# A change to a kernel

A Trainium2 kernel in raw Bass. Each change is traced through the code before it is run; then its result is given, and at the end why.

## The inputs

From the reference program:

~~~python
kernel_name = 'mk_adaln_ffn_d2_seqx_r4_a1afc7'
~~~

The reference program's inputs, by name, type and shape:

~~~text
x: float32 [32, 64, 1024]
cond_128: float32 [32, 128]
fside_S_0: float32 [64]
L0_cond_weight: float32 [64, 16, 9]
L0_cond_c_weight: float32 [64, 128]
L0_ffn_weight: float32 [1024, 1024]
L0_ffn_bias: float32 [1024]
L0_ffn_lora_A: float32 [3, 16, 1024]
L0_ffn_lora_B: float32 [3, 1024, 16]
L0_ffn_lora_start_indices: int32 [4]
L1_cond_W0: float32 [128, 128]
L1_cond_b0: float32 [128]
L1_cond_W1: float32 [128, 128]
L1_cond_b1: float32 [128]
L1_cond_W2: float32 [128, 8]
L1_cond_b2: float32 [8]
L1_cond_weight: float32 [8, 64, 64, 1]
L1_cond_bias_k: float32 [8, 64]
L1_ffn_A: float32 [64, 16, 1024]
L1_ffn_B: float32 [64, 1024, 16]
L1_ffn_Wr: float32 [64, 1024]
~~~

## The kernel

This version passes the check below.

~~~python
from contextlib import ExitStack
import concourse.bass as bass
from concourse import mybir
F32 = mybir.dt.float32
F32R = mybir.dt.float32r
I32 = mybir.dt.int32
ALU = mybir.AluOpType
ACT = mybir.ActivationFunctionType
AX_X = mybir.AxisListType.X
P = 128
NB, C, L = 32, 64, 1024
GROUPS = 4
GB = NB // GROUPS
NT = GB * C // P
TOK = NT * P
CG, CI, TAPS = 4, 16, 9
PH = 8
Q = L // PH
NCH = L // P
HALF = 512
KR_E, RANK, TOPK = 64, 16, 16
LORA = 3 * 16
FIRST = (("ident", 128), ("cond", 32), ("c_weight", 64), ("fside", 1), ("frow", 64), ("b0", 1), ("b1", 1), ("w2", 8), ("b2", 8))
LATER = (("mix_b", 64), ("batch_row", 32), ("adapter", 1), ("one", 1), ("mix_w", 512))
LORA_LO = 64
LORA_M = LORA_LO + LORA
KC = 8
PIECES = 24
SLOTS = 3
RING = 24
LAG = 3
WARM_UP = 12
NEG = -3.0e38
def adaln_ffn_kernel(nc, conv_x, x, taps, pieces, first_consts, hidden_w, later_consts, lora_a, lora_b,
                     starts, wr, expand, spread, out):
    with ExitStack() as ctx:
        def sb(name, shape, dt=F32):
            return ctx.enter_context(nc.sbuf_tensor(name, shape, dt))
        def sem(name):
            return ctx.enter_context(nc.semaphore(name))
        raw = sb("raw", [P, SLOTS, L])
        piece_hi = sb("piece_hi", [P, SLOTS, L], F32R)
        piece_lo = sb("piece_lo", [P, SLOTS, L], F32R)
        x1 = sb("x1", [P, NT, L])
        conv_in = sb("conv_in", [P, GB, CG, Q + 1])
        u_hi = sb("u_hi", [P, NCH, TOK], F32R)
        u_lo = sb("u_lo", [P, NCH, TOK], F32R)
        v_hi = sb("v_hi", [P, NCH, TOK], F32R)
        v_lo = sb("v_lo", [P, NCH, TOK], F32R)
        ring = sb("ring", [P, SLOTS, TOK])
        toep = sb("toep", [P, CG, 2, P])
        ones = sb("ones", [P, P])
        cond_bc = sb("cond_bc", [P, NB, C])
        mixb_bc = sb("mixb_bc", [P, NB, C])
        agg = sb("agg", [P, NT, C])
        agg_part = sb("agg_part", [P, NT, C])
        blockdiag = sb("blockdiag", [P, NT, P])
        expand_r = sb("expand_r", [P, L], F32R)
        lora_a_r = sb("lora_a_r", [P, PH, LORA_M], F32R)
        lora_m1 = sb("lora_m1", [P, L], F32R)
        lora_m2 = sb("lora_m2", [P, L], F32R)
        wr_r = sb("wr_r", [P, NCH, P], F32R)
        lora_h = sb("lora_h", [P, TOK])
        lora_s1 = sb("lora_s1", [P, TOK], F32R)
        lora_s2 = sb("lora_s2", [P, TOK], F32R)
        lora_mask = sb("lora_mask", [P, NB])
        score_t = sb("score_t", [P, TOK])
        top = sb("top", [P, NT, 16])
        left = sb("left", [P, 2, NT, KR_E])
        expd = sb("expd", [P, NT, KR_E])
        gate = sb("gate", [P, NT, KR_E])
        stat = sb("stat", [P, 3, NT])
        gate_r = sb("gate_r", [P, TOK], F32R)
        gate_x = sb("gate_x", [P, 2, TOK])
        consts1 = sb("consts1", [P, sum(w for _, w in FIRST)])
        consts2 = sb("consts2", [P, sum(w for _, w in LATER)])
        starts_i = sb("starts_i", [P, 4], I32)
        starts_f = sb("starts_f", [P, 4])
        hid = sb("hid", [P, 2, NB])
        ctx_t = sb("ctx_t", [P, GB])
        biases = sb("biases", [NB, 2, C])
        att = sb("att", [NB, 3, KC])
        attstat = sb("attstat", [NB, 3])
        att_t = sb("att_t", [P, NB])
        att_pair = sb("att_pair", [P, NB // 2, KC])
        def columns(tile, names, name):
            at = 0
            for n, w in names:
                if n == name:
                    return tile[:, at:at + w]
                at += w
        ident, cond_t, cw_t, fs, frow, b0s, b1s, w2s, b2s = (columns(consts1, FIRST, n) for n, _ in FIRST)
        mixb, brow, acol, ecol, mixw = (columns(consts2, LATER, n) for n, _ in LATER)
        mixw = mixw.rearrange("p (k c) -> p k c", c=C)
        lora_a_raw = score_t[:, 0:PH * LORA].rearrange("p (k m) -> p k m", m=LORA)
        wr_raw = blockdiag[:, :, :].rearrange("p t n -> p (t n)").rearrange("p (k m) -> p k m", m=KR_E)
        w0s = gate[:, 0:2, :].rearrange("p t e -> p (t e)")
        w1s = gate[:, 2:4, :].rearrange("p t e -> p (t e)")
        hidden_stage = gate[:, :, :].rearrange("p t e -> p (t e)")
        att_diag = expd[:, :, :].rearrange("p t e -> p (t e)").rearrange("p (b k) -> p b k", k=KC)
        reached = left[:, 0, 0:2, :].rearrange("p t e -> p (t e)").rearrange("p (n b) -> p n b", b=NB)
        count = left[:, 0, 2, :].rearrange("p (n b) -> p n b", b=NB)
        expand_stage, lora_b_stage = x1[:, 0, :], x1[:, 1, :]
        diag = x1[0:C, 2, 0:GB * C].rearrange("p (b c) -> p b c", b=GB)
        banks = [ctx.enter_context(nc.psum_tensor(f"bank{i}", [P, HALF], F32)) for i in range(8)]
        s_first = sem("s_first")
        s_hidden_w = sem("s_hidden_w")
        s_taps = [sem(f"s_taps{cg}") for cg in range(CG)]
        s_later = sem("s_later")
        s_starts = sem("s_starts")
        s_lora_a = sem("s_lora_a")
        s_lora_b = sem("s_lora_b")
        s_wr = sem("s_wr")
        s_expand = sem("s_expand")
        s_ones = sem("s_ones")
        s_p_ctx = sem("s_p_ctx")
        s_p_hid = sem("s_p_hid")
        s_p_logit = sem("s_p_logit")
        s_p_ctx_bc = sem("s_p_ctx_bc")
        s_p_att = sem("s_p_att")
        s_hid = sem("s_hid")
        s_att_exp = sem("s_att_exp")
        s_ctx_bc = sem("s_ctx_bc")
        s_out_ctx = sem("s_out_ctx")
        s_out_mixb = sem("s_out_mixb")
        s_rest_bc = sem("s_rest_bc")
        s_mixb_bc = sem("s_mixb_bc")
        s_const_hi = sem("s_const_hi")
        s_ctx = sem("s_ctx")
        s_att = sem("s_att")
        s_mixb = sem("s_mixb")
        s_adapter = sem("s_adapter")
        s_const_lo = sem("s_const_lo")
        s_agg = sem("s_agg")
        s_raw = [sem(f"s_raw{i}") for i in range(SLOTS)]
        s_piece_hi = sem("s_piece_hi")
        s_piece_lo = sem("s_piece_lo")
        s_piece_used = sem("s_piece_used")
        s_convin = [sem(f"s_convin{t}") for t in range(NT)]
        s_x = sem("s_x")
        s_conv = sem("s_conv")
        s_lora_h = sem("s_lora_h")
        s_lora_masked = sem("s_lora_masked")
        s_lora_s = sem("s_lora_s")
        s_lora_lo = sem("s_lora_lo")
        s_ffn = sem("s_ffn")
        s_fin = sem("s_fin")
        s_x1 = sem("s_x1")
        s_bd = sem("s_bd")
        s_mix = sem("s_mix")
        s_ring = sem("s_ring")
        s_hi = sem("s_hi")
        s_lo = sem("s_lo")
        s_score = sem("s_score")
        s_score_t = sem("s_score_t")
        s_score_n = sem("s_score_n")
        s_topk = sem("s_topk")
        s_exp = sem("s_exp")
        s_recip = sem("s_recip")
        s_settled = sem("s_settled")
        s_gate = sem("s_gate")
        s_gate_t = sem("s_gate_t")
        s_gate_hi = sem("s_gate_hi")
        s_gate_lo = sem("s_gate_lo")
        s_spread = sem("s_spread")
        s_gate_x = sem("s_gate_x")
        s_h = sem("s_h")
        s_out = sem("s_out")
        s_stored = sem("s_stored")
        def raw_landed(eng, g, n):
            eng.wait_ge(s_raw[n % SLOTS], g * (16 * PIECES // SLOTS) + 16 * (n // SLOTS + 1))
        def u_conv(u, b):
            return u[:, :, b * C:(b + 1) * C].rearrange("p j (g o) -> p g j o", g=CG)
        def ring_conv(item):
            return ring[:, item % SLOTS, :].rearrange("p (g j o) -> p g j o", g=CG, j=PH)
        def load_taps(eng, cg):
            tap, ci = CI, taps.shape[2] * CI
            windows = bass.AP(taps.tensor, taps.offset + cg * CI * ci, [[tap, PH], [ci, CI], [1, 2 * P]])
            eng.dma_start(toep[:, cg].rearrange("r h n -> r (h n)"), windows).then_inc(s_taps[cg], 16)
        def settled(eng):
            eng.sem_inc(s_settled, 1)
        CONV0, MIX0, H0 = 0, 8, 16
        block = ctx.enter_context(nc.Block())
        @block.sync
        def _(sp):
            def load_piece(n):
                sp.dma_start(raw[:, n % SLOTS, :], pieces[n % PIECES]).then_inc(s_raw[n % SLOTS], 16)
            def load_conv_in(g, t):
                sp.dma_start(conv_in[:, 2 * t:2 * t + 2].rearrange("p b g q -> p (b g q)"),
                             conv_x[bass.ds(g, 1), t].rearrange("a p n -> (a p) n")).then_inc(s_convin[t], 16)
            def load_x(g, t):
                sp.dma_start(x1[:, t, :], x[bass.ds(g, 1), t].rearrange("a p n -> (a p) n")).then_inc(s_x, 16)
            load_conv_in(0, 0)
            load_taps(sp, 1)
            load_taps(sp, 3)
            sp.dma_start(hidden_stage, hidden_w).then_inc(s_hidden_w, 16)
            load_conv_in(0, 1)
            load_conv_in(0, 2)
            load_piece(0)
            load_conv_in(0, 3)
            sp.dma_start(starts_i[:, :], starts.to_broadcast([P, 4])).then_inc(s_starts, 16)
            load_piece(1)
            sp.dma_start(consts2[:, :], later_consts).then_inc(s_later, 16)
            sp.dma_start(lora_a_raw, lora_a).then_inc(s_lora_a, 16)
            load_piece(2)
            sp.dma_start(lora_b_stage, lora_b).then_inc(s_lora_b, 16)
            sp.dma_start(wr_raw, wr).then_inc(s_wr, 16)
            sp.dma_start(expand_stage, expand).then_inc(s_expand, 16)
            def group(g, first, last):
                for n in range(PIECES):
                    sp.wait_ge(s_piece_lo, g * PIECES + n + 1)
                    load_piece(n + SLOTS)
                    if n == 1 and first:
                        sp.wait_ge(s_const_hi, 5)
                        sp.wait_ge(s_const_lo, 3)
                        sp.wait_ge(s_p_ctx_bc, 1)
                        for t in range(NT):
                            load_x(0, t)
                    if n == 1 and not last:
                        sp.wait_ge(s_conv, g * GB + GB)
                        for t in range(NT):
                            load_conv_in(g + 1, t)
                    if n == 21:
                        store_half(g, 0)
                store_half(g, 1)
                if not last:
                    sp.wait_ge(s_stored, g * (16 * 2 * NT) + 16 * 2 * NT)
                    for t in range(NT):
                        load_x(g + 1, t)
            def store_half(g, h):
                for t in range(NT):
                    sp.wait_ge(s_out, g * 8 + 8 + h * NT + t + 1)
                    sp.dma_start(out[bass.ds(g, 1), t, :, h * HALF:(h + 1) * HALF].rearrange("a p n -> (a p) n"),
                                 x1[:, t, h * HALF:(h + 1) * HALF]).then_inc(s_stored, 16)
            group(0, True, False)
            with sp.Fori(1, GROUPS - 1) as g:
                group(g, False, False)
            group(GROUPS - 1, False, True)
            sp.wait_ge(s_stored, 16 * 2 * NT * GROUPS)
            for n in range(SLOTS):
                sp.wait_ge(s_raw[n], 16 * (GROUPS * PIECES // SLOTS + 1))
        @block.gpsimd
        def _(pool):
            pool.memset(ones[:, :], 1.0).then_inc(s_ones, 1)
            pool.memset(lora_a_r[:, :, :].bitcast(F32), 0.0).then_inc(s_ones, 1)
            pool.memset(lora_s2[:, :].bitcast(F32), 0.0).then_inc(s_ones, 1)
            pool.wait_ge(s_ones, 3)
            pool.memset(lora_s2[96:P, :].bitcast(F32), 1.0).then_inc(s_ones, 1)
            pool.wait_ge(s_ones, 4)
            def adapters():
                step = 0
                def then(ins, wait=True):
                    nonlocal step
                    ins.then_inc(s_adapter, 1)
                    step += 1
                    if wait:
                        pool.wait_ge(s_adapter, step)
                pool.wait_ge(s_later, 16)
                pool.wait_ge(s_starts, 16)
                then(pool.tensor_copy(starts_f[:, :], starts_i[:, :]))
                for n in range(4):
                    then(pool.tensor_scalar(reached[:, n, :], brow, starts_f[:, n:n + 1], None, ALU.is_ge), n == 3)
                low, high, least = count[:, 0, :], count[:, 1, :], lora_mask[:, :]
                then(pool.tensor_scalar(low, reached[:, 0, :], -1.0, 2.0, ALU.mult, ALU.add))
                then(pool.tensor_tensor(low, low, reached[:, 1, :], ALU.mult))
                then(pool.tensor_tensor(low, low, reached[:, 0, :], ALU.add))
                then(pool.tensor_tensor(high, reached[:, 3, :], low, ALU.subtract), False)
                then(pool.tensor_scalar(least, reached[:, 2, :], 3.0, None, ALU.mult))
                then(pool.tensor_tensor(high, high, reached[:, 2, :], ALU.mult))
                then(pool.tensor_tensor(high, high, least, ALU.add))
                then(pool.tensor_tensor(high, high, low, ALU.add))
                then(pool.tensor_scalar(lora_mask[:, :], high, 2.0, acol, ALU.subtract, ALU.is_equal))
            def mix_weights(g):
                at = slice(g * NT, (g + 1) * NT)
                step = g * (2 * KC - 1)
                for k in range(KC):
                    weight = att_pair[:, at, k:k + 1].to_broadcast([P, NT, C])
                    matrix = mixw[:, k:k + 1, :].to_broadcast([P, NT, C])
                    if k == 0:
                        pool.tensor_tensor(agg[:, :, :], weight, matrix, ALU.mult).then_inc(s_agg, 1)
                    else:
                        pool.tensor_tensor(agg_part[:, :, :], weight, matrix, ALU.mult).then_inc(s_agg, 1)
                        pool.wait_ge(s_agg, step + 2 * k)
                        pool.tensor_tensor(agg[:, :, :], agg[:, :, :], agg_part[:, :, :], ALU.add).then_inc(s_agg, 1)
                        pool.wait_ge(s_agg, step + 2 * k + 1)
            def onto_diagonal():
                for b in range(2):
                    rows = slice(b * C, (b + 1) * C)
                    pool.tensor_copy(blockdiag[rows, :, rows], agg[rows, :, :]).then_inc(s_bd, 1)
            adapters()
            pool.wait_ge(s_att, 4)
            mix_weights(0)
            pool.wait_ge(s_const_lo, 3)
            pool.memset(blockdiag[:, :, :], 0.0).then_inc(s_ones, 1)
            pool.wait_ge(s_ones, 5)
            for g in range(GROUPS):
                pool.wait_ge(s_conv, g * GB + 1)
                onto_diagonal()
                if g < GROUPS - 1:
                    pool.wait_ge(s_ffn, g * 8 + 1)
                    pool.wait_ge(s_bd, 2 * g + 2)
                    mix_weights(g + 1)
        @block.scalar
        def _(act):
            load_taps(act, 0)
            load_taps(act, 2)
            act.dma_start(consts1[:, :], first_consts).then_inc(s_first, 16)
            def hidden(n):
                act.wait_ge(s_p_hid, n + 1)
                if n == 0:
                    act.wait_ge(s_first, 16)
                act.activation(hid[:, n, :], banks[0][:, 0:NB], ACT.Gelu, bias=(b0s, b1s)[n]).then_inc(s_hid, 1)
            def spread_first():
                act.wait_ge(s_p_ctx_bc, 1)
                act.activation(cond_bc[:, 0:GB, :].rearrange("p b c -> p (b c)"), banks[1][:, :],
                               ACT.Copy).then_inc(s_ctx_bc, 1)
            def biases_out(n, ready, step, done):
                act.wait_ge(ready, step)
                act.dma_start(spread[n:n + 1, :].rearrange("a (b c) -> (a b) c", c=C), biases[:, n, :]).then_inc(done, 16)
            def biases_spread(n, to, b0, landed, done):
                act.wait_ge(landed, 16)
                act.dma_start(to[:, b0:, :].rearrange("p b c -> p (b c)"),
                              spread[n:n + 1, b0 * C:].to_broadcast([P, (NB - b0) * C])).then_inc(done, 16)
            def logits_exp():
                act.wait_ge(s_att, 1)
                act.activation(att[:, 0, :], banks[2][0:NB, 0:KC], ACT.Exp, bias=attstat[:, 0:1],
                               accum_out=attstat[:, 1:2]).then_inc(s_att_exp, 1)
            def const_hi(n):
                if n != 2:
                    act.wait_ge((s_lora_a, s_lora_b, None, s_wr, s_expand)[n], 16)
                if n == 0:
                    act.wait_ge(s_ones, 4)
                to, of = ((lora_a_r[:, :, 0:LORA], lora_a_raw), (lora_m1[:, :], lora_b_stage),
                          (lora_m2[0:LORA_LO, :], x1[0:LORA_LO, 1, :]), (wr_r[:, :, 0:KR_E], wr_raw),
                          (expand_r[:, :], expand_stage))[n]
                act.activation(to, of, ACT.Copy).then_inc(s_const_hi, 1)
            def first_after_conv(b):
                if b == 0:
                    hidden(1)
                if b == 2:
                    biases_out(0, s_ctx, 3, s_out_ctx)
                if b == 3:
                    split_piece(0, 0)
                if b == 4:
                    split_piece(0, 1)
                if b == 5:
                    const_hi(0)
                    logits_exp()
                if b == 6:
                    split_piece(0, 2)
            def split_piece(g, n):
                raw_landed(act, g, n)
                act.activation(piece_hi[:, n % SLOTS, :], raw[:, n % SLOTS, :], ACT.Copy).then_inc(s_piece_hi, 1)
            def next_piece(g, n):
                if 8 <= n < 16:
                    act.wait_ge(s_h, g * NCH + n - 7)
                elif n in (19, 23):
                    act.wait_ge(s_fin, g * 8 + n - 15)
                else:
                    act.wait_ge(s_piece_used, g * 14 + (n if n < 8 else n - 8 - (n > 19)) + 1)
                split_piece(g, n + SLOTS)
            def split_hi(g, item, to, of):
                act.wait_ge(s_ring, g * RING + item + 1)
                act.activation(to, of, ACT.Copy).then_inc(s_hi, 1)
            def group(g, first):
                if first:
                    hidden(0)
                    spread_first()
                for b in range(GB):
                    split_hi(g, CONV0 + b, u_conv(u_hi, b), ring_conv(CONV0 + b))
                    if first:
                        first_after_conv(b)
                if first:
                    for n in range(1, 4):
                        const_hi(n)
                next_piece(g, 0)
                if first:
                    const_hi(4)
                next_piece(g, 1)
                if first:
                    biases_out(1, s_mixb, 3, s_out_mixb)
                    biases_spread(0, cond_bc, GB, s_out_ctx, s_rest_bc)
                act.wait_ge(s_lora_masked, g + 1)
                act.activation(lora_s1[0:LORA_M, :], lora_h[0:LORA_M, :], ACT.Identity,
                               bias=ecol[0:LORA_M, 0:1]).then_inc(s_lora_s, 1)
                act.activation(lora_s2[LORA_LO:LORA_M, :], lora_h[0:LORA, :], ACT.Copy).then_inc(s_lora_s, 1)
                for n in range(2, 8):
                    next_piece(g, n)
                    if first and n == 2:
                        biases_spread(1, mixb_bc, 0, s_out_mixb, s_mixb_bc)
                for c in range(NCH):
                    split_hi(g, MIX0 + c, v_hi[:, c, :], ring[:, (MIX0 + c) % SLOTS, :])
                act.wait_ge(s_score, g + 1)
                act.activation(score_t[:, :], banks[4][:, :], ACT.Copy).then_inc(s_score_t, 1)
                next_piece(g, 8)
                act.wait_ge(s_topk, 7 * g + 3)
                for t in range(NT):
                    act.activation(expd[:, t, :], left[:, 1, t, :], ACT.Exp,
                                   bias=stat[:, 0, t:t + 1]).then_inc(s_exp, 1)
                next_piece(g, 9)
                act.wait_ge(s_gate_t, g + 1)
                act.activation(gate_r[0:KR_E, :], banks[6][0:KR_E, :], ACT.Copy).then_inc(s_gate_hi, 1)
                next_piece(g, 10)
                def spread(c):
                    act.wait_ge(s_spread, g * NCH + c + 1)
                    if c >= 2:
                        act.wait_ge(s_ring, g * RING + H0 + c - 1)
                    act.activation(gate_x[:, c % 2, :], banks[(7, 5)[c % 2]][:, :], ACT.Copy).then_inc(s_gate_x, 1)
                for c in range(0, NCH, 2):
                    spread(c)
                    spread(c + 1)
                    for k in (c, c + 1):
                        split_hi(g, H0 + k, u_hi[:, k, :], ring[:, (H0 + k) % SLOTS, :])
                        if k != c or c == NCH - 2:
                            next_piece(g, 11 + c // 2 + (k == NCH - 1))
                for n in range(16, PIECES):
                    next_piece(g, n)
            group(0, True)
            with act.Fori(1, GROUPS) as g:
                group(g, False)
        @block.vector
        def _(dve):
            dve.wait_ge(s_ones, 4)
            dve.sem_inc(s_out, 8)
            def context():
                dve.wait_ge(s_first, 16)
                dve.wait_ge(s_p_ctx, 1)
                dve.tensor_scalar(ctx_t[0:C, :], banks[3][0:C, 0:GB], fs[0:C], None, ALU.add).then_inc(s_ctx, 1)
                dve.wait_ge(s_ctx, 1)
                dve.tensor_tensor(diag, ident[0:C, None, 0:C].to_broadcast([C, GB, C]),
                                  ctx_t[0:C, :, None].to_broadcast([C, GB, C]), ALU.mult).then_inc(s_ctx, 1)
            def rest_of_context():
                dve.wait_ge(s_p_ctx, 2)
                dve.tensor_copy(biases[:, 0, :], banks[2][0:NB, 0:C]).then_inc(s_ctx, 1)
            def softmax_max():
                dve.wait_ge(s_p_logit, 1)
                dve.tensor_reduce(attstat[:, 0:1], banks[2][0:NB, 0:KC], AX_X, ALU.max, negate=True).then_inc(s_att, 1)
            def softmax():
                dve.wait_ge(s_att_exp, 1)
                dve.reciprocal(attstat[:, 2:3], attstat[:, 1:2]).then_inc(s_att, 1)
                dve.wait_ge(s_att, 2)
                dve.tensor_scalar(att[:, 1, :], att[:, 0, :], attstat[:, 2:3], None, ALU.mult).then_inc(s_att, 1)
                dve.wait_ge(s_att, 3)
                dve.tensor_tensor(att_diag[0:NB], ident[0:NB, 0:NB, None].to_broadcast([NB, NB, KC]),
                                  att[:, 1, None, :].to_broadcast([NB, NB, KC]), ALU.mult).then_inc(s_mixb, 1)
            def mix_weights():
                dve.wait_ge(s_p_att, 1)
                dve.tensor_copy(att_t[0:KC, :], banks[6][0:KC, 0:NB]).then_inc(s_mixb, 1)
                dve.wait_ge(s_p_att, 2)
                both = banks[5][:, 0:NB * KC].rearrange("p (t b k) -> p t b k", b=2, k=KC)
                dve.tensor_copy(att_pair[0:C], both[0:C, :, 0, :])
                dve.tensor_copy(att_pair[C:P], both[C:P, :, 1, :]).then_inc(s_att, 1)
            def mix_bias():
                dve.wait_ge(s_p_att, 3)
                dve.tensor_copy(biases[:, 1, :], banks[4][0:NB, 0:C]).then_inc(s_mixb, 1)
            def const_lo(n):
                dve.wait_ge(s_const_hi, (1, 2, 4)[n])
                to, of, hi = ((lora_a_r[:, :, LORA_LO:LORA_M], lora_a_raw, lora_a_r[:, :, 0:LORA]),
                              (lora_m2[LORA_LO:P, :], x1[LORA_LO:P, 1, :], lora_m1[LORA_LO:P, :]),
                              (wr_r[:, :, KR_E:P], wr_raw, wr_r[:, :, 0:KR_E]))[n]
                dve.tensor_tensor(to, of, hi.bitcast(F32), ALU.subtract).then_inc(s_const_lo, 1)
            def first_after_conv(b):
                if b == 1:
                    rest_of_context()
                if b == 4:
                    split_piece(0, 0)
                if b == 5:
                    softmax_max()
                if b == 6:
                    split_piece(0, 1)
                if b == 7:
                    softmax()
            def first_in_ffn0():
                split_piece(0, 2)
                const_lo(0)
                mix_weights()
                const_lo(1)
                const_lo(2)
                split_piece(0, SLOTS)
                mix_bias()
                split_piece(0, SLOTS + 1)
                dve.wait_ge(s_adapter, 14)
            def split_piece(g, n):
                dve.wait_ge(s_piece_hi, g * PIECES + n + 1)
                dve.tensor_tensor(piece_lo[:, n % SLOTS, :], raw[:, n % SLOTS, :],
                                  piece_hi[:, n % SLOTS, :].bitcast(F32), ALU.subtract).then_inc(s_piece_lo, 1)
            def ring_free(g, item):
                dve.wait_ge(s_lo, g * RING + item + 1)
            def split_lo(g, item, to, of, hi):
                dve.wait_ge(s_hi, g * RING + item + 1)
                dve.tensor_tensor(to, of, hi, ALU.subtract).then_inc(s_lo, 1)
            dve.sem_inc(s_lo, SLOTS)
            def group(g, first):
                def conv_lo(b):
                    split_lo(g, CONV0 + b, u_conv(u_lo, b), ring_conv(CONV0 + b), u_conv(u_hi, b).bitcast(F32))
                for b in range(GB):
                    if first and b == 0:
                        context()
                    dve.wait_ge(s_conv, g * GB + b + 1)
                    if b == 0:
                        dve.wait_ge(s_ctx_bc, 1)
                    ring_free(g, CONV0 + b)
                    bias = cond_bc[:, bass.ds(g * GB + b, 1), :].rearrange("p a (g o) -> p (a g) o", g=CG)
                    dve.tensor_tensor(ring_conv(CONV0 + b),
                                      banks[4 + b % 4][:, :].rearrange("p (g j o) -> p g j o", g=CG, j=PH),
                                      bias[:, :, None, :].to_broadcast([P, CG, PH, CI]), ALU.add).then_inc(s_ring, 1)
                    if b:
                        conv_lo(b - 1)
                    if first:
                        first_after_conv(b)
                conv_lo(GB - 1)
                if first:
                    first_in_ffn0()
                else:
                    split_piece(g, SLOTS)
                    split_piece(g, SLOTS + 1)
                dve.wait_ge(s_lora_h, g + 1)
                mask = lora_mask[0:LORA_M, bass.ds(g * GB, GB)]
                dve.tensor_tensor(lora_h[0:LORA_M, :].rearrange("p (b c) -> p b c", b=GB),
                                  banks[4][0:LORA_M, :].rearrange("p (b c) -> p b c", b=GB),
                                  mask[:, :, None].to_broadcast([LORA_M, GB, C]), ALU.mult).then_inc(s_lora_masked, 1)
                dve.wait_ge(s_lora_s, 2 * g + 1)
                dve.wait_ge(s_lora_masked, g + 1)
                dve.tensor_tensor(lora_s2[0:LORA, :], lora_h[0:LORA, :], lora_s1[0:LORA, :].bitcast(F32),
                                  ALU.subtract).then_inc(s_lora_lo, 1)
                split_piece(g, 5)
                dve.wait_ge(s_x, g * (16 * NT) + 16 * NT)
                for h in range(2):
                    for t in range(NT):
                        dve.wait_ge(s_ffn, g * 8 + h * NT + t + 1)
                        half = x1[:, t, h * HALF:(h + 1) * HALF]
                        dve.tensor_tensor(half, half, banks[4 * h + t][:, :], ALU.add).then_inc(s_x1, 1)
                    for n in ((6, 7, 8, 9), ())[h]:
                        split_piece(g, n)
                if first:
                    dve.wait_ge(s_mixb_bc, 16)
                def mix_lo(c):
                    split_lo(g, MIX0 + c, v_lo[:, c, :], ring[:, (MIX0 + c) % SLOTS, :], v_hi[:, c, :].bitcast(F32))
                for c in range(NCH):
                    dve.wait_ge(s_mix, g * NCH + c + 1)
                    ring_free(g, MIX0 + c)
                    bias = mixb_bc[:, bass.ds(g * GB, GB), :].rearrange("p b c -> p (b c)")
                    dve.tensor_tensor(ring[:, (MIX0 + c) % SLOTS, :], banks[1 + c % 3][:, :], bias,
                                      ALU.add).then_inc(s_ring, 1)
                    if c >= 1:
                        mix_lo(c - 1)
                mix_lo(NCH - 1)
                split_piece(g, 10)
                dve.wait_ge(s_score_n, g + 1)
                scores = left[:, 1, :, :]
                dve.tensor_reduce(scores.rearrange("p t e -> p (t e)"),
                                  banks[5][:, :].rearrange("p (t a e) -> p t e a", t=NT, a=2), AX_X,
                                  ALU.add).then_inc(s_topk, 1)
                dve.wait_ge(s_topk, 7 * g + 1)
                settled(dve)
                for t in range(NT):
                    last = dve.max(top[:, t, 0:8], scores[:, t, :])
                last.then_inc(s_topk, 1)
                dve.wait_ge(s_topk, 7 * g + 2)
                dve.tensor_scalar(stat[:, 0, :], top[:, :, 0:1].rearrange("p t a -> p (t a)"), -1.0, None,
                                  ALU.mult).then_inc(s_topk, 1)
                settled(dve)
                for t in range(NT):
                    last = dve.match_replace(left[:, 0, t, :], top[:, t, 0:8], scores[:, t, :], NEG)
                last.then_inc(s_topk, 1)
                dve.wait_ge(s_topk, 7 * g + 4)
                settled(dve)
                for t in range(NT):
                    last = dve.max(top[:, t, 8:16], left[:, 0, t, :])
                last.then_inc(s_topk, 1)
                dve.wait_ge(s_exp, g * NT + NT)
                settled(dve)
                dve.wait_ge(s_topk, 7 * g + 5)
                settled(dve)
                for t in range(NT):
                    last = dve.match_replace(left[:, 1, t, :], top[:, t, 8:16], left[:, 0, t, :], NEG)
                last.then_inc(s_topk, 1)
                dve.wait_ge(s_topk, 7 * g + 6)
                for t in range(NT):
                    last = dve.scalar_tensor_tensor(out=expd[:, t, :], in0=left[:, 1, t, :], scalar=NEG,
                                                    in1=expd[:, t, :], op0=ALU.is_equal, op1=ALU.mult,
                                                    accum_out=stat[:, 1, t:t + 1])
                last.then_inc(s_topk, 1)
                dve.wait_ge(s_topk, 7 * g + 7)
                dve.reciprocal(stat[:, 2, :], stat[:, 1, :]).then_inc(s_recip, 1)
                dve.wait_ge(s_recip, g + 1)
                for t in range(NT):
                    dve.tensor_scalar(gate[:, t, :], expd[:, t, :], stat[:, 2, t:t + 1], 2.0, ALU.mult,
                                      ALU.mult).then_inc(s_gate, 1)
                split_piece(g, 11)
                split_piece(g, 12)
                dve.wait_ge(s_gate_t, g + 1)
                dve.wait_ge(s_gate_hi, g + 1)
                dve.tensor_tensor(gate_r[KR_E:P, :], banks[6][0:KR_E, :], gate_r[0:KR_E, :].bitcast(F32),
                                  ALU.subtract).then_inc(s_gate_lo, 1)
                split_piece(g, 13)
                def gated(c):
                    dve.wait_ge(s_h, g * NCH + c + 1)
                    dve.wait_ge(s_gate_x, g * NCH + c + 1)
                    ring_free(g, H0 + c)
                    dve.tensor_tensor(ring[:, (H0 + c) % SLOTS, :], banks[c % 4][:, :], gate_x[:, c % 2, :],
                                      ALU.mult).then_inc(s_ring, 1)
                for c in range(0, NCH, 2):
                    for k in (c, c + 1):
                        if c < NCH - 2:
                            gated(k)
                    for k in (c, c + 1):
                        if c == NCH - 2:
                            gated(k)
                        split_lo(g, H0 + k, u_lo[:, k, :], ring[:, (H0 + k) % SLOTS, :], u_hi[:, k, :].bitcast(F32))
                        if k != c or c == NCH - 2:
                            split_piece(g, 14 + c // 2 + (k == NCH - 1))
                for h in range(2):
                    for n in ((19, 20, 21), (22, 23, 24, 25))[h]:
                        split_piece(g, n)
                    for t in range(NT):
                        dve.wait_ge(s_fin, g * 8 + h * NT + t + 1)
                        half = x1[:, t, h * HALF:(h + 1) * HALF]
                        dve.tensor_tensor(half, half, banks[4 - 4 * h + t][:, :], ALU.add).then_inc(s_out, 1)
                split_piece(g, 26)
            group(0, True)
            dve.wait_ge(s_rest_bc, 16)
            with dve.Fori(1, GROUPS) as g:
                group(g, False)
        @block.tensor
        def _(pe):
            pe.wait_ge(s_ones, 1)
            for _ in range(WARM_UP):
                pe.matmul(banks[7][:, 0:P], ones[:, :], ones[:, :], start=True, stop=True)
            def context():
                pe.wait_ge(s_first, 16)
                pe.matmul(banks[3][0:C, 0:GB], cw_t, cond_t[:, 0:GB], start=True, stop=True).then_inc(s_p_ctx, 1)
            def hidden(n):
                if n == 0:
                    pe.wait_ge(s_hidden_w, 16)
                if n:
                    pe.wait_ge(s_hid, 1)
                pe.matmul(banks[0][:, 0:NB], (w0s, w1s)[n], (cond_t, hid[:, 0, :])[n], start=True,
                          stop=True).then_inc(s_p_hid, 1)
            def rest_of_context():
                pe.matmul(banks[2][0:NB, 0:C], cond_t, cw_t, start=True, stop=False)
                pe.matmul(banks[2][0:NB, 0:C], ones[0:1, 0:NB], frow[0:1, :], start=False,
                          stop=True).then_inc(s_p_ctx, 1)
            def logits():
                pe.wait_ge(s_hid, 2)
                pe.wait_ge(s_ctx, 3)
                pe.matmul(banks[2][0:NB, 0:KC], hid[:, 1, :], w2s, start=True, stop=False)
                pe.matmul(banks[2][0:NB, 0:KC], ones[0:1, 0:NB], b2s[0:1, :], start=False,
                          stop=True).then_inc(s_p_logit, 1)
            def first_after_conv(b):
                if b == 0:
                    context()
                    hidden(0)
                if b == 1:
                    pe.wait_ge(s_ctx, 2)
                    pe.matmul(banks[1][:, :], ones[0:C, :], diag.rearrange("p b c -> p (b c)"), start=True,
                              stop=True).then_inc(s_p_ctx_bc, 1)
                    rest_of_context()
                if b == 2:
                    hidden(1)
                if b == 5:
                    logits()
            def mix_weights():
                pe.wait_ge(s_mixb, 1)
                pe.wait_ge(s_ring, CONV0 + 7)
                pe.transpose(banks[6][0:KC, 0:NB], att[:, 1, :], ident[0:NB, 0:NB]).then_inc(s_p_att, 1)
                pe.matmul(banks[5][:, 0:NB * KC], ones[0:NB, :], att_diag[0:NB].rearrange("p b k -> p (b k)"),
                          start=True, stop=True).then_inc(s_p_att, 1)
            def mix_bias():
                pe.wait_ge(s_mixb, 2)
                pe.wait_ge(s_later, 16)
                pe.wait_ge(s_ring, CONV0 + 5)
                pe.matmul(banks[4][0:NB, 0:C], att_t[0:KC, :], mixb[0:KC, :], start=True, stop=True).then_inc(s_p_att, 1)
            def product(to, left_hi, left_lo, right_hi, right_lo, first, last):
                pe.matmul(to, left_hi, right_hi, start=first, stop=False)
                pe.matmul(to, left_hi, right_lo, start=False, stop=False)
                return pe.matmul(to, left_lo, right_hi, start=False, stop=last)
            def piece_ready(g, n):
                pe.wait_ge(s_piece_lo, g * PIECES + n + 1)
            def split_done(g, item):
                pe.wait_ge(s_lo, g * RING + item + 1 + SLOTS)
            def columns_piece(n, c):
                return (piece_hi[:, n % SLOTS, c * HALF:(c + 1) * HALF], piece_lo[:, n % SLOTS, c * HALF:(c + 1) * HALF])
            def group(g, first):
                for b in range(GB):
                    if b % 2 == 0:
                        pe.wait_ge(s_convin[b // 2], g * 16 + 16)
                    if b < 4:
                        pe.wait_ge(s_out, g * 8 + b + 1)
                    else:
                        pe.wait_ge(s_ring, g * RING + CONV0 + b - 3)
                    for cg in range(CG):
                        if first and b == 0:
                            pe.wait_ge(s_taps[cg], 16)
                        for h in range(2):
                            mm = pe.matmul(banks[4 + b % 4][:, cg * P:(cg + 1) * P], conv_in[:, b, cg, h:h + Q],
                                           toep[:, cg, 1 - h, :], start=(h == 0), stop=(h == 1))
                    mm.then_inc(s_conv, 1)
                    if first:
                        first_after_conv(b)
                def ffn_piece(n):
                    h, j = n // 4, n % 4
                    piece_ready(g, n)
                    for t in range(NT):
                        if n == 0:
                            pe.wait_ge(s_out, g * 8 + 4 + t + 1)
                            split_done(g, CONV0 + 2 * t + 1)
                        for c in range(2):
                            k = 2 * j + c
                            mm = product(banks[4 * h + t][:, :], u_hi[:, k, t * P:(t + 1) * P],
                                         u_lo[:, k, t * P:(t + 1) * P], *columns_piece(n, c), k == 0, False)
                        if t == NT - 1:
                            mm.then_inc(s_piece_used, 1)
                        if j == 3:
                            lora_second(h, t)
                def lora_second(h, t):
                    if t == 0:
                        pe.wait_ge(s_lora_s, 2 * g + 2)
                        pe.wait_ge(s_lora_lo, g + 1)
                        if first and h == 0:
                            pe.wait_ge(s_const_hi, 3)
                            pe.wait_ge(s_const_lo, 2)
                    pe.matmul(banks[4 * h + t][:, :], lora_s1[0:LORA_M, t * P:(t + 1) * P],
                              lora_m1[0:LORA_M, h * HALF:(h + 1) * HALF], start=False, stop=False)
                    pe.matmul(banks[4 * h + t][:, :], lora_s2[0:LORA_M + 1, t * P:(t + 1) * P],
                              lora_m2[0:LORA_M + 1, h * HALF:(h + 1) * HALF], start=False,
                              stop=True).then_inc(s_ffn, 1)
                if first:
                    pe.wait_ge(s_ctx_bc, 1)
                    pe.wait_ge(s_att_exp, 1)
                ffn_piece(0)
                if first:
                    mix_weights()
                ffn_piece(1)
                if first:
                    mix_bias()
                    ffn_piece(2)
                    pe.wait_ge(s_mixb, 3)
                    pe.wait_ge(s_const_lo, 1)
                for k in range(NCH):
                    for part in (u_hi, u_lo):
                        mm = pe.matmul(banks[4][0:LORA_M, :], lora_a_r[:, k, :], part[:, k, :],
                                       start=(k == 0 and part is u_hi), stop=(k == NCH - 1 and part is u_lo))
                mm.then_inc(s_lora_h, 1)
                if not first:
                    ffn_piece(2)
                ffn_piece(3)
                pe.wait_ge(s_lora_masked, g + 1)
                for n in (4, 5, 6, 7):
                    ffn_piece(n)
                def mix(c):
                    if c == 0:
                        pe.wait_ge(s_bd, 2 * g + 2)
                        pe.wait_ge(s_x1, g * 8 + 4)
                    if c == 4:
                        pe.wait_ge(s_x1, g * 8 + 8)
                    if c >= 3:
                        pe.wait_ge(s_ring, g * RING + MIX0 + c - 2)
                    for t in range(NT):
                        mm = pe.matmul(banks[1 + c % 3][:, t * P:(t + 1) * P], x1[:, t, c * P:(c + 1) * P],
                                       blockdiag[:, t, :], start=True, stop=True)
                    mm.then_inc(s_mix, 1)
                def score(c):
                    split_done(g, MIX0 + c)
                    if first and c == 0:
                        pe.wait_ge(s_const_lo, 3)
                    if c == 0:
                        pe.wait_ge(s_x1, g * 8 + 5)
                    pe.matmul(banks[4][:, :], wr_r[:, c, :], v_hi[:, c, :], start=(c == 0), stop=False)
                    mm = pe.matmul(banks[4][:, :], wr_r[:, c, :], v_lo[:, c, :], start=False, stop=(c == NCH - 1))
                    if c == NCH - 1:
                        mm.then_inc(s_score, 1)
                def h_part(c, ks):
                    n = 8 + c
                    if ks[0] == 0:
                        piece_ready(g, n)
                        if c >= 4:
                            pe.wait_ge(s_ring, g * RING + H0 + c - 3)
                    for k in ks:
                        if c == 0:
                            split_done(g, MIX0 + k)
                        cols = slice(k * P, (k + 1) * P)
                        mm = product(banks[c % 4][:, :], piece_hi[:, n % SLOTS, cols], piece_lo[:, n % SLOTS, cols],
                                     v_hi[:, k, :], v_lo[:, k, :], k == 0, k == NCH - 1)
                    if ks[-1] == NCH - 1:
                        mm.then_inc(s_h, 1)
                def spread(c):
                    if c == 0:
                        pe.wait_ge(s_gate_hi, g + 1)
                        pe.wait_ge(s_gate_lo, g + 1)
                    if c >= 2:
                        pe.wait_ge(s_gate_x, g * NCH + c - 1)
                    pe.matmul(banks[(7, 5)[c % 2]][:, :], expand_r[:, c * P:(c + 1) * P], gate_r[:, :],
                              start=True, stop=True).then_inc(s_spread, 1)
                for c in range(NCH + LAG):
                    if c < NCH:
                        mix(c)
                    if c >= LAG:
                        score(c - LAG)
                        h_part(0, (c - LAG,))
                h_part(1, (0,))
                pe.wait_ge(s_score_t, g + 1)
                for t in range(NT):
                    mm = pe.transpose(banks[5][:, t * P:(t + 1) * P], score_t[:, t * P:(t + 1) * P], ident)
                mm.then_inc(s_score_n, 1)
                front, back = (0, 1, 2, 3), (4, 5, 6, 7)
                h_part(1, (1, 2, 3) + back)
                h_part(2, front + back)
                for t in range(NT):
                    pe.wait_ge(s_gate, g * NT + t + 1)
                    settled(pe)
                    mm = pe.transpose(banks[6][0:KR_E, t * P:(t + 1) * P], gate[:, t, :], ident)
                mm.then_inc(s_gate_t, 1)
                for c in range(3, NCH):
                    h_part(c, front)
                    if c < 7:
                        spread(2 * (c - 3))
                        spread(2 * (c - 3) + 1)
                    h_part(c, back)
                for n in range(16, PIECES):
                    h, j = (n - 16) // 4, n % 4
                    piece_ready(g, n)
                    if n == 16:
                        pe.wait_ge(s_gate_x, g * NCH + NCH)
                    if h == 0:
                        split_done(g, H0 + 2 * j + 1)
                    for t in range(NT):
                        for c in range(2):
                            k = 2 * j + c
                            mm = product(banks[4 - 4 * h + t][:, :], u_hi[:, k, t * P:(t + 1) * P],
                                         u_lo[:, k, t * P:(t + 1) * P], *columns_piece(n, c), k == 0, k == NCH - 1)
                        if j < 3 and t == NT - 1:
                            mm.then_inc(s_piece_used, 1)
                        if j == 3:
                            mm.then_inc(s_fin, 1)
            group(0, True)
            with pe.Fori(1, GROUPS) as g:
                group(g, False)
def kernel(x, cond_128, fside_S_0, L0_cond_weight, L0_cond_c_weight, L0_ffn_weight, L0_ffn_bias,
           L0_ffn_lora_A, L0_ffn_lora_B, L0_ffn_lora_start_indices, L1_cond_W0, L1_cond_b0, L1_cond_W1,
           L1_cond_b1, L1_cond_W2, L1_cond_b2, L1_cond_weight, L1_cond_bias_k, L1_ffn_A, L1_ffn_B, L1_ffn_Wr):
    import numpy as np
    import concourse.bacc as bacc
    from concourse.bass_utils import run_bass_kernel_spmd
    x = np.asarray(x)
    padded = np.pad(x, ((0, 0), (0, 0), (TAPS // 2, TAPS // 2)))
    conv_x = padded.reshape(GROUPS, NT, 2, CG, CI, Q + 1, PH).transpose(0, 1, 6, 4, 2, 3, 5)[:, :, ::-1]
    taps = np.asarray(L0_cond_weight).reshape(CG, CI, CI, TAPS).transpose(0, 2, 3, 1)[:, :, ::-1, :]
    taps = np.pad(taps, ((0, 0), (0, 0), (PH - 1, PH - 1), (0, 0)))
    w = np.asarray(L0_ffn_weight).reshape(2, HALF, Q, 4, 2).transpose(0, 3, 2, 4, 1).reshape(8, P, L)
    a = np.asarray(L1_ffn_A).reshape(NCH, P, NCH, P).transpose(0, 3, 2, 1).reshape(8, P, L)
    b = (np.asarray(L1_ffn_B).transpose(0, 2, 1).reshape(4, 2, P, 2, HALF)
         .transpose(3, 0, 2, 1, 4).reshape(8, P, L))
    eye = np.eye(P, dtype=np.float32)
    rows = np.arange(P)
    adapter = (rows % LORA_LO) // RANK
    def side_by_side(names, parts):
        for (name, width), part in zip(names, parts, strict=True):
            assert part.shape[1] == width, name
        return np.concatenate([np.pad(v, ((0, P - v.shape[0]), (0, 0))) for v in parts], axis=1)
    mix_w = np.asarray(L1_cond_weight).reshape(KC, C, C).transpose(2, 0, 1).reshape(C, KC * C)
    adapters = np.asarray(L0_ffn_lora_B).transpose(0, 2, 1).reshape(LORA, L)
    adapters = np.pad(np.concatenate([adapters, np.asarray(L0_ffn_bias).reshape(1, L)]),
                      ((0, LORA_LO - LORA - 1), (0, 0)))
    arrays = {
        "conv_x": conv_x.reshape(GROUPS, NT, P, 2 * CG * (Q + 1)),
        "x": x.reshape(GROUPS, NT, P, L),
        "taps": taps,
        "pieces": np.concatenate([w, a, b]),
        "first_consts": side_by_side(FIRST, [
            eye, np.asarray(cond_128).T, np.asarray(L0_cond_c_weight).T, np.asarray(fside_S_0).reshape(C, 1),
            np.asarray(fside_S_0).reshape(1, C),
            np.asarray(L1_cond_b0).reshape(P, 1), np.asarray(L1_cond_b1).reshape(P, 1),
            np.asarray(L1_cond_W2), np.asarray(L1_cond_b2).reshape(1, KC)]),
        "hidden_w": np.concatenate([np.asarray(L1_cond_W0), np.asarray(L1_cond_W1)], axis=1),
        "later_consts": side_by_side(LATER, [
            np.asarray(L1_cond_bias_k), np.tile(np.arange(NB, dtype=np.float32), (P, 1)),
            adapter.astype(np.float32).reshape(P, 1), (rows == LORA).astype(np.float32).reshape(P, 1),
            np.concatenate([mix_w, mix_w])]),
        "lora_a": np.asarray(L0_ffn_lora_A).reshape(LORA, Q, PH).transpose(1, 2, 0),
        "lora_b": np.concatenate([adapters, adapters]),
        "starts": np.asarray(L0_ffn_lora_start_indices).reshape(1, 4),
        "wr": np.asarray(L1_ffn_Wr).reshape(KR_E, NCH, P).transpose(2, 1, 0),
        "expand": np.tile(np.repeat(np.eye(KR_E, dtype=np.float32), RANK, axis=1), (2, 1)),
    }
    nc = bacc.Bacc("TRN2", target_bir_lowering=False, num_devices=1)
    aps = {}
    for name, v in arrays.items():
        arrays[name] = v = np.ascontiguousarray(v)
        aps[name] = nc.dram_tensor(name, v.shape, mybir.dt.from_np(v.dtype), kind="ExternalInput").ap()
    out = nc.dram_tensor("out", (GROUPS, NT, P, L), F32, kind="ExternalOutput").ap()
    spread = nc.dram_tensor("spread", (2, NB * C), F32, kind="Internal").ap()
    adaln_ffn_kernel(nc, **aps, spread=spread, out=out)
    result = run_bass_kernel_spmd(nc, [arrays], core_ids=[0]).results[0]["out"]
    return result.reshape(NB, C, L)
~~~

## The check

Each version is built for the chip and then run in the instruction-level simulator with its race detector on. The run must end, and the outputs must be finite and agree with the reference within bounds. A version can fail by a data race, a semaphore race, a deadlock, NaN or inf, wrong values, a read of memory that it has not written, or a refusal by the build. The simulator fills memory that was never written with NaN and refuses most reads of bytes that still belong to an earlier tile.

## Change 1, to the kernel above

~~~diff
--- before.py
+++ after.py
@@ -514,11 +514,14 @@
                 else:
                     split_piece(g, SLOTS)
                     split_piece(g, SLOTS + 1)
-                dve.wait_ge(s_lora_h, g + 1)
-                mask = lora_mask[0:LORA_M, bass.ds(g * GB, GB)]
-                dve.tensor_tensor(lora_h[0:LORA_M, :].rearrange("p (b c) -> p b c", b=GB),
-                                  banks[4][0:LORA_M, :].rearrange("p (b c) -> p b c", b=GB),
-                                  mask[:, :, None].to_broadcast([LORA_M, GB, C]), ALU.mult).then_inc(s_lora_masked, 1)
+                for h in range(2):
+                    dve.wait_ge(s_lora_h, 2 * g + h + 1)
+                    mask = lora_mask[0:LORA_M, bass.ds(g * GB + h * GB // 2, GB // 2)]
+                    tokens = slice(h * TOK // 2, (h + 1) * TOK // 2)
+                    last = dve.tensor_tensor(lora_h[0:LORA_M, tokens].rearrange("p (b c) -> p b c", c=C),
+                                             banks[4 + h][0:LORA_M, tokens].rearrange("p (b c) -> p b c", c=C),
+                                             mask[:, :, None].to_broadcast([LORA_M, GB // 2, C]), ALU.mult)
+                last.then_inc(s_lora_masked, 1)
                 dve.wait_ge(s_lora_s, 2 * g + 1)
                 dve.wait_ge(s_lora_masked, g + 1)
                 dve.tensor_tensor(lora_s2[0:LORA, :], lora_h[0:LORA, :], lora_s1[0:LORA, :].bitcast(F32),
@@ -737,11 +740,13 @@
                     ffn_piece(2)
                     pe.wait_ge(s_mixb, 3)
                     pe.wait_ge(s_const_lo, 1)
-                for k in range(NCH):
-                    for part in (u_hi, u_lo):
-                        mm = pe.matmul(banks[4][0:LORA_M, :], lora_a_r[:, k, :], part[:, k, :],
-                                       start=(k == 0 and part is u_hi), stop=(k == NCH - 1 and part is u_lo))
-                mm.then_inc(s_lora_h, 1)
+                for h in range(2):
+                    tokens = slice(h * TOK // 2, (h + 1) * TOK // 2)
+                    for k in range(NCH):
+                        for part in (u_hi, u_lo):
+                            mm = pe.matmul(banks[4 + h][0:LORA_M, tokens], lora_a_r[:, k, :], part[:, k, tokens],
+                                           start=(k == 0 and part is u_hi), stop=(k == NCH - 1 and part is u_lo))
+                    mm.then_inc(s_lora_h, 1)
                 if not first:
                     ffn_piece(2)
                 ffn_piece(3)
~~~

### Trace

1. The diff in order.
 - Vector hunk: one masked multiply of `banks[4]` becomes two. Half h waits `s_lora_h >= 2*g + h + 1`, reads `banks[4 + h][0:112, tokens]` and `lora_mask` at columns `g*8 + h*8//2`, width 4, and writes `lora_h[0:112, tokens]`. Only the second increments `s_lora_masked`.
 - Tensor hunk: one 16-matmul group of 512 columns in `banks[4]` becomes two groups of 16 matmuls of 256 columns, in `banks[4]` columns 0:256 and `banks[5]` columns 256:512. Each half's last matmul increments `s_lora_h`.

2. Sizes. GB = 8, NT = 4, TOK = 512, C = 64, LORA_M = 112. `h * TOK // 2` gives 0 and 256; `(h + 1) * TOK // 2` gives 256 and 512. `GB // 2` is 4, and `"p (b c) -> p b c", c=C` on 256 columns gives b = 4. The mask broadcast is [112, 4, 64], so all three shapes agree. In h = 1, token 256 is batch 4, and the mask starts at g*8 + 4. For g = 3 it covers columns 28 to 31 of NB = 32, within bounds. Precedence in `g * GB + h * GB // 2` evaluates `(h * GB) // 2` on Python integers, so a loop register is only multiplied by 8 and offset. That form already appears in `bass.ds(g * GB + b, 1)`.

3. Counts of `s_lora_h`. PE adds two per group. Group 0: 1, 2; group 1: 3, 4; group 3: 7, 8. DVE waits for 1, 2 in group 0, 3, 4 in group 1, and 7, 8 in group 3. The only printed waits on this semaphore are the changed ones. Could an early increment satisfy the wrong wait? All increments come from PE matmuls, which the Trainium skill's TensorE page says complete in program order, so value 2g+1 means half 0 of group g is finished. Closed.

4. `s_lora_masked` still rises once per group. ACT's `act.wait_ge(s_lora_masked, g + 1)` precedes its read of all 512 columns of `lora_h`. Is the half-0 write covered, having no increment? It is the earlier of two multiplies on DVE, and only the second carries the increment. The skill's ScalarE/VectorE queues are strict FIFO, and the DRAIN description has the next op start only after the pipe empties. That skill warns, however, that the DRAIN does not make a same-engine read-after-write safe without a semaphore. Here the DVE reader does have one: `dve.wait_ge(s_lora_masked, g + 1)` stands before the subtraction. Half 1 neither reads nor overwrites half 0's bytes. Its increment occurs at completion of the later instruction, behind the earlier one in a strict in-order pipe. That ordering covers both ACT and DVE readers.

5. What was in bank 5 before the new matmuls? In group 0, `mix_weights()` on PE writes `banks[5][:, 0:256]`, and DVE reads it in the two `att_pair` copies. PE's new writes are columns 256:512, but `start=True` and the collision rule concern the whole bank. Does anything hold PE until those reads end? PE executes `pe.wait_ge(s_mixb, 3)` before the LoRA loop. `s_mixb` gets 1 from `att_diag`, 2 from `att_t`, and 3 from `mix_bias`'s copy. In `first_in_ffn0()`, `mix_weights()` with both `att_pair` copies precedes `const_lo(1)`, `const_lo(2)`, `split_piece(0, 3)` and `mix_bias()`. Value 3 therefore follows the bank 5 reads in DVE order, with several instructions between. The bank 4 read by `mix_bias` carries the increment itself. Both banks are free.

6. Bank 5 in groups 1 to 3. Conv b = 1 and b = 5 use it. Is the DVE read of b = 5 finished? `ffn_piece(0)` at t = 2 waits `split_done(g, 5)`, and at t = 3 `split_done(g, 7)`. The lo split of item 5 needs `s_hi` for item 5, which ACT raises only after `s_ring` for item 5, whose increment is on the add that read bank 5. Both pieces precede the LoRA loop on PE, so the read has ended. ACT's gate spread reads of bank 5 in the previous group ended before `pe.wait_ge(s_gate_x, g * NCH + NCH)` at piece 16. Closed.

7. Who next writes banks 4 and 5? Pieces 2 and 3 have h = 0 and use banks 0 to 3. `lora_second(0, t)` also uses banks 0 to 3. Piece 4 writes `banks[4]` and `banks[5]`, behind `pe.wait_ge(s_lora_masked, g + 1)`. That value is raised after both masked reads, so neither bank is overwritten early.

8. Concurrency during the halves. After half 0's increment, DVE reads bank 4 while PE writes bank 5. The skill's PSUM page allows different banks at once. Half 1's DVE read of bank 5 starts only after `s_lora_h` reaches 2g+2, when PE has moved to banks 0 to 3. Were both halves kept in bank 4 this would collide; `4 + h` separates them.

9. Accumulation bits. Half h starts with `start=True` at k = 0, `u_hi` only, and its own bank sees no other group until it ends. The 15 others accumulate on columns whose bits are set. Piece 4 later starts both banks with `k == 0`, which clears the leftovers. DVE reads only the columns each half wrote: 0:256 in bank 4 and 256:512 in bank 5. No never-written PSUM element is read. Partitions 48 to 63 come from the zero columns of `lora_a_r`, still written by the matmul.

10. Operands. The stationary operand is `lora_a_r[:, k, :]`, F32R, 112 columns. The moving operand is 256 contiguous F32R columns of `u_hi` or `u_lo`, and output is fp32 within one 2 KiB bank. Each DVE multiply takes one PSUM tensor and one SBUF mask, starting at partition 0, and writes SBUF. This obeys the one-PSUM-input rule.

11. Reuse of `lora_h` across groups. DVE's half 0 write of group g waits for `s_lora_h >= 2g+1`. PE reached that after `lora_second` of group g-1 had waited `s_lora_s >= 2g` and `s_lora_lo >= g`, so ACT's two reads and DVE's subtraction from the old group are over. Half 0 starts earlier than the old single multiply did, but this chain already binds it.

12. `u_hi`/`u_lo` reads: half 1 rereads all eight k. Later overwrites by ACT and DVE at H0 items follow `s_ring` H0, which follows `s_h` from PE matmuls issued later. Closed.

13. Deadlock. Between the two `s_lora_h` increments PE executes no wait, so DVE's second wait is always met. DVE has already done pieces 3 and 4 before these waits. PE's pieces 2 and 3 need `s_piece_lo` at most g*24 + 4, which is met. Piece 5 on DVE follows the mask as before.

14. Names. `h` at group level in both blocks is rebound by later `for h` loops. `ffn_piece` binds its own `h = n // 4` and `lora_second` takes it as a parameter. `last`, `mask`, `tokens` and `mm` are rebound before later uses. No captured name changes meaning.

15. Weighing. No fault was found. The riskiest new access is PE's write of bank 5 in group 0 beside the `att_pair` reads. `pe.wait_ge(s_mixb, 3)` closes it through DVE order, and `s_lora_masked` closes the overwrite by piece 4. Each output column sums the same products in the same order, so values should agree. The forecast is that the version passes.

Verdict before the run: it passes the check (chance of passing: 94 in 100).

### Result

The version passed the check. It also gave the right result on a Trainium2 chip.

## Why change 1 passed

A near version failed with a data race:

~~~text
PsumBankConflict: PSUM bank conflict (core 0): DVE READ(bank4) and the earlier PE WRITE(bank4) both use PSUM bank 4, partitions 0-31, and nothing orders them: the earlier instruction is PE instruction #191 and engine DVE is only synchronized with PE instructions through #175.
Prior Instruction I-2053 :  PE Matmult out=[dt.float32@bank4_set+256:[[512, 112], [1, 256]]] in=[dt.float32r@u_lo_set+3840:[[4096, 128], [1, 256]], dt.float32r@lora_a_r_set+784:[[896, 128], [1, 112]]] start_tensor_calc=False stop_tensor_calc=True tile_size=(128, 128) tile_position=(0, 0)  update:S[s_lora_h]++1
[cut]
~~~

From that version to this one:

~~~diff
--- before.py
+++ after.py
@@ -520,5 +520,5 @@
                     tokens = slice(h * TOK // 2, (h + 1) * TOK // 2)
                     last = dve.tensor_tensor(lora_h[0:LORA_M, tokens].rearrange("p (b c) -> p b c", c=C),
-                                             banks[4][0:LORA_M, tokens].rearrange("p (b c) -> p b c", c=C),
+                                             banks[4 + h][0:LORA_M, tokens].rearrange("p (b c) -> p b c", c=C),
                                              mask[:, :, None].to_broadcast([LORA_M, GB // 2, C]), ALU.mult)
                 last.then_inc(s_lora_masked, 1)
@@ -745,5 +745,5 @@
                     for k in range(NCH):
                         for part in (u_hi, u_lo):
-                            mm = pe.matmul(banks[4][0:LORA_M, tokens], lora_a_r[:, k, :], part[:, k, tokens],
+                            mm = pe.matmul(banks[4 + h][0:LORA_M, tokens], lora_a_r[:, k, :], part[:, k, tokens],
                                            start=(k == 0 and part is u_hi), stop=(k == NCH - 1 and part is u_lo))
                     mm.then_inc(s_lora_h, 1)
~~~

The riskiest point is DVE reading half 0 while PE computes half 1. `s_lora_h` reaches `2*g + 1` after the first 16 matmuls, DVE passes its h = 0 wait, and PE goes straight on to the next 16 with no wait. The line that keeps this right is the PE output `banks[4 + h][0:LORA_M, tokens]`, matched by the same index in the DVE read: bank 4 is read while bank 5 is written.

The near version had `banks[4]` in both places. Its message names a DVE read of bank 4 and PE instruction #191, the write at bank 4 offset 256 that increments `s_lora_h`, with DVE synchronized only through #175. The gap of 16 is exactly one half's matmuls, so the reader is likely the h = 0 multiply. Disjoint columns did not help. The deciding rule, in the message and on the Trainium skill's PSUM page, is that two engines' accesses to one bank and quadrant must be ordered.

Bank 5 is free beforehand: in group 0 `pe.wait_ge(s_mixb, 3)` follows the `att_pair` reads in DVE order, and later groups pass `split_done(g, CONV0 + 2 * t + 1)`. Afterwards `pe.wait_ge(s_lora_masked, g + 1)` holds piece 4 off both banks.

The trace in hindsight. The forecast was right. Step 8 decided it, and even foresaw the near version's collision ("Were both halves kept in bank 4 this would collide"); steps 5, 6 and 7 closed bank 5 before and after.

Step 14 is false in one detail: "in both blocks is rebound by later `for h` loops". On PE the later group-level rebinding is `h, j = (n - 16) // 4, n % 4`, an assignment inside `for n`, not a `for h` loop; the conclusion stands.

Step 4 rests partly on inference: the skill's DRAIN text says an instruction that is not held starts earlier, so completion of the first multiply before the second's increment is not stated there. The pass shows that the checker accepts one increment on the second multiply, and the chip's right result is consistent with it.

To carry over. When one PSUM group is split so that another engine can read the first part early, check that the part still being written is in a different bank or quadrant from the part being read, since disjoint columns do not separate them. Then check what frees the newly used bank before the first write and what guards its next overwrite.
